# A change to a kernel

A Trainium2 kernel in Tile for eight cores. Each change is traced through the code before it is run; then its result is given, and at the end why.

## The inputs

From the reference program:

~~~python
kernel_name = 'mk_macaron_d1_jaxref_r8_591c04'
~~~

The reference program's inputs, by name, type and shape, before any split over the cores:

~~~text
L0_attn_x: bfloat16 [4, 512, 128]
L0_attn_Wa: bfloat16 [128, 16]
L0_attn_ba: bfloat16 [16]
L0_attn_We: bfloat16 [128, 16]
L0_attn_be: bfloat16 [16]
L0_attn_Wi: bfloat16 [128, 128]
L0_attn_Wo: bfloat16 [128, 128]
L0_attn_Wv: bfloat16 [128, 128]
L0_attn_Wout: bfloat16 [128, 128]
L0_attn_chi: bfloat16 [16]
L0_attn_beta_p: bfloat16 [16]
L0_attn_iv_p: bfloat16 [16]
L0_attn_ov_p: bfloat16 [16]
L0_ffn_gate_w: bfloat16 [128, 8]
L0_ffn_Wg: bfloat16 [8, 128, 256]
L0_ffn_Wu: bfloat16 [8, 128, 256]
L0_ffn_Wd: bfloat16 [8, 256, 128]
~~~

## The kernel

This version passes the check below.

~~~python
from contextlib import ExitStack
import numpy as np
import concourse.bass as bass
import concourse.tile as tile
from concourse import mybir
from concourse.libnrt import (
    PhysicalAddress,
    get_dma_mask_from_physical,
    logical_to_physical_core_id,
    TRN2_NUM_CORES_PER_NODE as NODE,
)
BF = mybir.dt.bfloat16
F16 = mybir.dt.float16
F32 = mybir.dt.float32
ALU = mybir.AluOpType
AF = mybir.ActivationFunctionType
AX = mybir.AxisListType.X
N_ROUNDS = 5
STEP = [16.0 ** -(r + 1) for r in range(N_ROUNDS)]
SAFE = 64.0
def input_shard_spec():
    return {"L0_attn_x": (("core_a", "core_b"), None, None)}
def _consts():
    p = np.arange(128)
    j = p % 16
    c32 = np.zeros((128, 15), np.float32)
    c32[:, 0] = -j * STEP[0]
    c32[:, 1] = STEP[0] - j * STEP[1]
    for r in range(1, N_ROUNDS - 1):
        c32[:, 1 + r] = j * STEP[r] + STEP[r] - j * STEP[r + 1]
    c32[:, 5] = (j + 1) * STEP[-1]
    c32[p, 7 + p // 16] = STEP[-1]
    c16 = np.zeros((128, 3, 128), np.float16)
    c16[:, 0] = (p[:, None] // 16 == p[None, :] // 16)
    for j in p:
        c16[j, 1, j ^ 4] = -1.0 if j % 8 < 4 else 1.0
    for g in range(4):
        c16[p, 2, 16 * g + 4 * g + p // 32] = 1.0
    return c32, c16
def kernel(tc, ins, outs):
    nc = tc.nc
    out = outs[0]
    V, S, T, G = nc.vector, nc.scalar, nc.tensor, nc.gpsimd
    ET = mybir.EngineType
    def route(arm, rank):
        node = arm.logical - arm.logical % 8
        pd = logical_to_physical_core_id((node + rank) % NODE, arm.node_id_4, trn_type="TRN2")
        pa = PhysicalAddress.from_phys(pd, node_id=arm.node_id_4)
        return pa, get_dma_mask_from_physical(arm.pa.phys, pd)
    def peer_send(cc, dst, src, sem):
        n = None
        for arm in tc.SwitchCoreId([ET.Pool], n=4 * NODE):
            pa, mask = route(arm, arm.logical % 8 ^ 1)
            k = bin(mask).count("1")
            assert n in (None, k)
            n = k
            cc.remote_dma(dst, src, remote_sem=sem, pid=pa.pnc, routing_id=pa.rid, dma_engine_mask=mask)
        cc.wait_inc(sem, n, acquire=[dst])
    c32_np, c16_np = _consts()
    c32_d = nc.inline_tensor(c32_np, name="c32")
    c16_d = nc.inline_tensor(c16_np, name="c16")
    with (
        tc.sbuf_pool(name="const", bufs=1) as cp,
        tc.sbuf_pool(name="work", bufs=1) as wp,
        tc.sbuf_pool(name="rot", bufs=3) as rp,
        tc.sbuf_pool(name="probs", bufs=5) as pp,
        tc.psum_pool(name="psB", bufs=1) as pB,
        tc.psum_pool(name="psM", bufs=2) as pM,
        ExitStack() as phase,
    ):
        wrm = cp.tile([128, 512], BF, name="wrm")
        V.memset(wrm[:], 0.0)
        xb = cp.tile([128, 4, 128], BF, name="xb")
        S.preload_act_table_set("natural_log_exp_and_others")
        onesb = cp.tile([128, 128], BF, name="onesb")
        G.memset(onesb[:], 1.0)
        idb = cp.tile([128, 128], BF, name="idb")
        G.affine_select(out=idb[:], in_=onesb[:], pattern=[[-1, 128]], compare_op=ALU.is_equal, fill=0.0,
                        base=0, channel_multiplier=1)
        id16 = cp.tile([128, 128], F16, name="id16")
        G.tensor_copy(id16[:], idb[:])
        id16 = id16[:]
        id32 = cp.tile([128, 128], F32, name="id32")
        G.tensor_copy(id32[:], idb[:])
        id32 = id32[:]
        for arm in tc.SwitchCoreId([ET.SP, ET.Activation], n=4 * NODE):
            for k, eng in ((0, nc.sync), (1, nc.scalar)):
                hf = arm.logical % 2 ^ k
                eng.dma_start(
                    out=xb[:, 2 * k : 2 * k + 2],
                    in_=ins["L0_attn_x"][0, 256 * hf : 256 * hf + 256].rearrange("(p c) d -> p c d", c=2))
        gwb = cp.tile([128, 8], BF, name="gwb")
        nc.sync.dma_start(out=gwb[:], in_=ins["L0_ffn_gate_w"][:, :])
        c32 = cp.tile([128, 15], F32, name="c32s")
        c16 = cp.tile([128, 3, 128], F16, name="c16s")
        wg = cp.tile([128, 8, 256], BF, name="wg")
        wu = cp.tile([128, 8, 256], BF, name="wu")
        wd = cp.tile([128, 8, 2, 128], BF, name="wd")
        def load_experts(q):
            es = slice(4 * q, 4 * q + 4)
            nc.sync.dma_start(out=wg[:, es], in_=ins["L0_ffn_Wg"][es].rearrange("e d i -> d e i"))
            nc.sync.dma_start(out=wu[:, es], in_=ins["L0_ffn_Wu"][es].rearrange("e d i -> d e i"))
            nc.sync.dma_start(out=wd[:, es], in_=ins["L0_ffn_Wd"][es].rearrange("e (p h) d -> p e h d", h=2))
        load_experts(0)
        nc.scalar.dma_start(out=c32[:], in_=c32_d[:, :])
        nc.scalar.dma_start(out=c16[:], in_=c16_d[:, :, :])
        prm = cp.tile([128, 4], BF, name="prm")
        for i, nm in enumerate(["L0_attn_beta_p", "L0_attn_iv_p", "L0_attn_ov_p", "L0_attn_chi"]):
            src = ins[nm][:].unsqueeze(1).unsqueeze(2).to_broadcast([16, 8, 1])
            nc.sync.dma_start(out=prm[:, i : i + 1], in_=src)
        load_experts(1)
        wqk = cp.tile([128, 2, 128], BF, name="wqk")
        nc.sync.dma_start(out=wqk[:, 0], in_=ins["L0_attn_Wi"][:, :])
        nc.sync.dma_start(out=wqk[:, 1], in_=ins["L0_attn_Wo"][:, :])
        wv = cp.tile([128, 160], BF, name="wv")
        nc.sync.dma_start(out=wv[:, 0:128], in_=ins["L0_attn_Wv"][:, :])
        nc.sync.dma_start(out=wv[:, 128:144], in_=ins["L0_attn_We"][:, :])
        nc.sync.dma_start(out=wv[:, 144:160], in_=ins["L0_attn_Wa"][:, :])
        wo = cp.tile([128, 128], BF, name="wo")
        nc.sync.dma_start(out=wo[:], in_=ins["L0_attn_Wout"][:, :])
        bias = cp.tile([128, 32], BF, name="bias")
        nc.sync.dma_start(out=bias[:, 0:16], in_=ins["L0_attn_be"][:].unsqueeze(0).to_broadcast([128, 16]))
        nc.sync.dma_start(out=bias[:, 16:32], in_=ins["L0_attn_ba"][:].unsqueeze(0).to_broadcast([128, 16]))
        ones32 = cp.tile([16, 1], F32, name="ones32")
        G.memset(ones32[:], 1.0)
        blk = c16[:, 0]
        csum = cp.tile([128, 8], F32, name="csum")
        eps = cp.tile([128, 1], F32, name="eps")
        G.memset(eps[:], 1e-5)
        wqkz = cp.tile([128, 2, 16, 32], BF, name="wqkz")
        G.memset(wqkz[:], 0.0)
        va = [wp.tile([128, 2, 16, 10], F16, name=f"va{i}") for i in range(2)]
        for i in range(2):
            G.memset(va[i][:, :, :, 9:10], 1.0)
        affo = wp.tile([128, 2, 8], F32, name="affo")
        xTo = wp.tile([128, 256], F16, name="xTo")
        gath = wp.tile([128, 8, 256], BF, name="gath")
        V.memzero(gath[:])
        with tc.collective(
            replica_groups=[list(range(8))],
            shared_outs=[affo[:], xTo[:], gath[:]],
            sems=5,
        ) as cc, tc.manual_schedule(engines={ET.PE, ET.Activation, ET.DVE, ET.Pool}):
            def warm(n, cols=256):
                wps = pB.tile([128, 512], F32, name="wps", tag="at")
                for _ in range(n):
                    T.matmul(wps[:, 0:cols], lhsT=wrm[:, 0:128], rhs=wrm[:, 0:cols], start=True, stop=True)
            def warm2(n, cols):
                wps = pM.tile([128, 512], F32, name="wps", tag="m")
                for _ in range(n):
                    T.matmul(wps[:, 0:cols], lhsT=wrm[:, 0:128], rhs=wrm[:, 0:cols], start=True, stop=True)
            warm(4, 512)
            def rstd(rs, mv):
                S.activation(out=rs, in_=mv, func=AF.Ln, bias=eps[:])
                S.activation(out=rs, in_=rs, func=AF.Exp, scale=-0.5)
            def ffn(pF, x, nt, idx, nm, tail, pads):
                full = nt == 4
                st = wp.tile([128, nt, 6], F32, name="st" + nm)
                mv = wp.tile([128, nt, 2], F32, name="mv" + nm)
                rs = wp.tile([128, nt], F32, name="rs" + nm)
                xt = wp.tile([128, nt, 128], BF if full else F16, name="xt" + nm)
                n = nt // 2
                raws = [pool.tile([128, n, 128], x.dtype, name="raw", tag=tag) for pool, tag in ((pM, "m"), (pB, "y"))]
                lg = pM.tile([128, 512], F32, name="m", tag="m")
                lgv = lg[:, 0 : 8 * nt].rearrange("p (t e) -> p t e", e=8)
                for g, raw in enumerate(raws):
                    ts = range(n * g, n * g + n)
                    for t in ts:
                        T.transpose(raw[:, t - n * g], x[:, t], idx)
                    for t in ts:
                        V.bn_stats(st[:, t], x[:, t])
                    for t in ts:
                        V.bn_aggr(mv[:, t], st[:, t])
                    S.copy(xt[:, n * g : n * g + n], raw[:])
                    warm(*pads[g])
                if full:
                    T.matmul(lg[:, 32:40], lhsT=onesb[:], rhs=gwb[:], start=True, stop=True)
                    V.tensor_copy(csum[:], lg[:, 32:40])
                for t in range(nt):
                    T.matmul(lgv[:, t], lhsT=xt[:, t], rhs=gwb[:], start=True, stop=True)
                rstd(rs[:], mv[:, :, 1])
                warm(*pads[2])
                z = wp.tile([128, nt, 8], F32, name="z" + nm)
                mx = wp.tile([128, nt], F32, name="mx" + nm)
                aff = wp.tile([128, nt, 8], F32, name="aff" + nm)
                den = wp.tile([128, nt], F32, name="den" + nm)
                bc = lambda a: a.unsqueeze(2).to_broadcast([128, nt, 8])
                V.tensor_tensor(out=z[:], in0=csum[:].unsqueeze(1).to_broadcast([128, nt, 8]),
                                in1=mv[:, :, 0:1].to_broadcast([128, nt, 8]), op=ALU.mult)
                V.tensor_tensor(out=z[:], in0=lgv, in1=z[:], op=ALU.subtract)
                V.tensor_reduce(out=mx[:], in_=z[:], op=ALU.max, axis=AX)
                V.tensor_tensor(out=z[:], in0=z[:], in1=bc(mx[:]), op=ALU.subtract)
                V.tensor_tensor(out=z[:], in0=z[:], in1=bc(rs[:]), op=ALU.mult)
                S.activation(out=aff[:], in_=z[:], func=AF.Exp)
                S.preload_act_table(AF.Silu)
                xn = wp.tile([128, 2, 128], F16, name="xn" + nm)
                xps = pM.tile([128, 2, 128], F16, name="m", tag="m")
                V.tensor_scalar(out=xn[:, 0], in0=x[:, 0], scalar1=mv[:, 0, 0:1], scalar2=rs[:, 0:1],
                                op0=ALU.subtract, op1=ALU.mult)
                T.transpose(xps[:, 0], xn[:, 0], id16)
                V.tensor_scalar(out=xn[:, 1], in0=x[:, 1], scalar1=mv[:, 1, 0:1], scalar2=rs[:, 1:2],
                                op0=ALU.subtract, op1=ALU.mult)
                T.transpose(xps[:, 1], xn[:, 1], id16)
                V.tensor_reduce(out=den[:], in_=aff[:], op=ALU.add, axis=AX)
                V.reciprocal(den[:], den[:])
                x16 = wp.tile([128, 2, 128], F16, name="x16" + nm)
                rep = wp.tile([128, 4, 8, 16], F32, name="rep" + nm)
                if full:
                    def norm_rep(eng, q, n):
                        eng.tensor_tensor(out=rep[:, q : q + n], in0=aff[:, q : q + n].unsqueeze(3).to_broadcast([128, n, 8, 16]),
                                          in1=den[:, q : q + n].unsqueeze(2).unsqueeze(3).to_broadcast([128, n, 8, 16]),
                                          op=ALU.mult)
                    norm_rep(G, 3, 1)
                    V.tensor_copy(x16[:], xps[:])
                    norm_rep(V, 0, 3)
                    aff_raw, aff = aff, wp.tile([128, 2, 8], F32, name="affn" + nm)
                else:
                    V.tensor_tensor(out=aff[:], in0=aff[:], in1=bc(den[:]), op=ALU.mult)
                    peer_send(cc, affo[:], aff[:], cc.sems[2])
                    V.tensor_copy(x16[:], xps[:])
                    V.tensor_copy(rep[:, 0:2], aff[:].unsqueeze(3).to_broadcast([128, 2, 8, 16]))
                y = wp.tile([128, 2, 128, 4], F16, name="y" + nm)
                yw = wp.tile([128, 2, 128, 8], F16, name="yw" + nm)
                gus, yps, hs, sls = {}, {}, {}, {}
                def pe_gu(e, k):
                    if e > 7:
                        return
                    gus[e, k] = pF.tile([128, 2, 256], F32, name="gu", tag=f"gu{k}")
                    for hf in range(2):
                        T.matmul(gus[e, k][:, hf], lhsT=(wg, wu)[k][:, e, hf::2], rhs=x16[:].rearrange("p t n -> p (t n)"),
                                 start=True, stop=True)
                def silu(e):
                    if e > 7:
                        return
                    sls[e] = rp.tile([128, 2, 256], F16, name="sl")
                    S.activation(out=sls[e][:], in_=gus[e, 0][:], func=AF.Silu)
                def mul_h(e):
                    if e > 7:
                        return
                    hs[e] = rp.tile([128, 2, 256], F16, name="h")
                    V.tensor_tensor(out=hs[e][:], in0=sls[e][:], in1=gus[e, 1][:], op=ALU.mult)
                def pe_y(e):
                    if e < 0:
                        return
                    if e % 2 == 0:
                        pool, tag = ((pB, "y"), (pM, "m"), (pB, "at"), (pM, "m"))[e // 2]
                        yps[e // 2] = pool.tile([128, 2, 2, 128], F32, name="yp", tag=tag)
                    for t in range(2):
                        for hf in range(2):
                            T.matmul(yps[e // 2][:, e % 2, t], lhsT=hs[e][:, hf, t * 128 : (t + 1) * 128], rhs=wd[:, e, hf],
                                     start=(hf == 0), stop=(hf == 1))
                def y_out(q, t):
                    S.copy(y[:, t, :, 2 * q : 2 * q + 2].rearrange("p d e -> p e d"), yps[q][:, :, t])
                def y_weigh(q):
                    for t in range(2):
                        V.tensor_tensor(out=yw[:, t, :, 2 * q : 2 * q + 2].rearrange("p d e -> p e d"), in0=yps[q][:, :, t],
                                        in1=w16[:, t, 2 * q : 2 * q + 2].unsqueeze(2).to_broadcast([128, 2, 128]),
                                        op=ALU.mult)
                thr = wp.tile([128, N_ROUNDS], F32, name="thr" + nm)
                bas = wp.tile([128, N_ROUNDS], F32, name="bas" + nm)
                cnt = wp.tile([128, N_ROUNDS], F32, name="cnt" + nm)
                ind16 = wp.tile([128, N_ROUNDS], F16, name="ind16" + nm)
                val = wp.tile([128, 1], F32, name="val" + nm)
                junk = wp.tile([128, 512], BF, name="junk" + nm)
                cst = lambda i: c32[:, i : i + 1]
                def count(r):
                    S.activation(out=junk[:], in_=at[:], func=AF.Sign, bias=thr[:, r : r + 1] if r else cst(0),
                                 accum_out=cnt[:, r : r + 1])
                jt = pM.tile([128, 512], F32, name="m", tag="m")
                tb = jt[:, 16:24]
                def update(r):
                    c1 = cnt[:, r : r + 1]
                    if r + 1 == N_ROUNDS:
                        V.tensor_scalar(out=val[:], in0=c1, scalar1=-257.0, scalar2=bas[:, r : r + 1], op0=ALU.is_ge, op1=ALU.add)
                        T.matmul(tb, lhsT=val[:].to_broadcast([128, 128]), rhs=c32[:, 7:15], start=True, stop=True)
                        return
                    V.tensor_scalar(out=ind16[:, r : r + 1], in0=c1, scalar1=-257.0, scalar2=None, op0=ALU.is_ge)
                    T.matmul(jt[:, r : r + 1], lhsT=blk, rhs=ind16[:, r : r + 1], start=True, stop=True)
                    t1 = thr[:, r + 1 : r + 2]
                    V.scalar_tensor_tensor(out=t1, in0=jt[:, r : r + 1], scalar=-STEP[r], in1=bas[:, r : r + 1] if r else cst(1),
                                           op0=ALU.mult, op1=ALU.add)
                    if r + 2 < N_ROUNDS:
                        G.tensor_tensor(out=bas[:, r + 1 : r + 2], in0=t1, in1=cst(2 + r), op=ALU.add)
                    else:
                        G.tensor_scalar(out=bas[:, r + 1 : r + 2], in0=t1, scalar1=cst(5), scalar2=-1.0 / (16 * STEP[-1]),
                                        op0=ALU.add, op1=ALU.mult)
                w = wp.tile([128, 2, 8], F32, name="w" + nm)
                w16 = wp.tile([128, 2, 8], F16, name="w16" + nm)
                def weights():
                    V.tensor_tensor(out=w[:], in0=aff[:, 0:2], in1=tb[:, 0:8].unsqueeze(1).to_broadcast([128, 2, 8]), op=ALU.is_ge)
                    V.tensor_tensor(out=w16[:], in0=w[:], in1=aff[:, 0:2], op=ALU.mult)
                def step(k):
                    pe_gu(k + 1, 1)
                    pe_y(k - 1)
                    pe_gu(k + 2, 0)
                    silu(k + 1)
                    mul_h(k)
                def aff_T(t):
                    T.transpose(at[:, t], rep[:, t].rearrange("p e j -> p (e j)"), id32)
                def pool_weigh(q):
                    for t in range(2):
                        G.tensor_tensor(out=yw[:, t, :, 2 * q : 2 * q + 2], in0=y[:, t, :, 2 * q : 2 * q + 2],
                                        in1=w16[:, t, 2 * q : 2 * q + 2].unsqueeze(1).to_broadcast([128, 128, 2]), op=ALU.mult)
                pe_gu(0, 0)
                pe_gu(0, 1)
                at = pB.tile([128, 4, 128], F32, name="at", tag="at")
                for t in range(nt):
                    aff_T(t)
                silu(0)
                tail(-1)
                pe_gu(1, 0)
                if full:
                    V.tensor_tensor(out=aff[:], in0=aff_raw[:, 0:2], in1=den[:, 0:2].unsqueeze(2).to_broadcast([128, 2, 8]),
                                    op=ALU.mult)
                else:
                    V.tensor_copy(rep[:, 2:4], affo[:].unsqueeze(3).to_broadcast([128, 2, 8, 16]))
                    for t in range(2):
                        aff_T(2 + t)
                count(0)
                step(0)
                tail(0)
                for k in range(1, 8):
                    r = k - 1
                    if r < N_ROUNDS:
                        update(r)
                        if r + 1 < N_ROUNDS:
                            count(r + 1)
                    step(k)
                    if r == N_ROUNDS - 1:
                        weights()
                    if k in (2, 3):
                        y_out(0, k - 2)
                    if k in (4, 5):
                        y_out(1, k - 4)
                    if k == 5:
                        pool_weigh(0)
                        pool_weigh(1)
                    tail(k)
                pe_y(7)
                acc = [pF.tile([128, 128], F32, name="acc", tag=f"gu{t}") for t in range(2)]
                y_weigh(2)
                for t in range(2):
                    for e in (0, 1, 4, 5, 2, 3):
                        T.matmul(acc[t][:], lhsT=id16, rhs=yw[:, t, :, e], start=(e == 0), stop=False)
                y_weigh(3)
                for t in range(2):
                    for e in (6, 7):
                        T.matmul(acc[t][:], lhsT=id16, rhs=yw[:, t, :, e], start=False, stop=(e == 7))
                return acc
            sg = cp.tile([128, 4], F32, name="sgp")
            gain = cp.tile([128, 1], F32, name="gain")
            ang = cp.tile([128, 2], F32, name="ang")
            cs = cp.tile([128, 2], F32, name="cs")
            rot = cp.tile([128, 2, 128], F16, name="rotm")
            def side(k):
                if k == -1:
                    S.activation(out=sg[:, 0:3], in_=prm[:, 0:3], func=AF.Tanh, scale=0.5)
                    S.activation(out=sg[:, 3:4], in_=prm[:, 3:4], func=AF.Tanh)
                    G.tensor_scalar(out=ang[:, 0:1], in0=sg[:, 0:1], scalar1=-float(np.pi / 2), scalar2=0.0,
                                    op0=ALU.mult, op1=ALU.add)
                    G.tensor_scalar(out=ang[:, 1:2], in0=sg[:, 0:1], scalar1=float(np.pi / 2), scalar2=float(np.pi / 2),
                                    op0=ALU.mult, op1=ALU.add)
                if k == 0:
                    S.activation(out=cs[:], in_=ang[:], func=AF.Sin)
                    G.tensor_scalar(out=sg[:, 1:3], in0=sg[:, 1:3], scalar1=0.5, scalar2=0.5, op0=ALU.mult, op1=ALU.add)
                    G.tensor_mul(gain[:], sg[:, 1:2], sg[:, 2:3])
                    G.tensor_mul(gain[:], gain[:], sg[:, 3:4])
                if k == 1:
                    G.tensor_scalar(out=cs[:], in0=cs[:], scalar1=gain[:], scalar2=0.0, op0=ALU.mult, op1=ALU.add)
                    G.tensor_copy(wqkz[:, :, :, 0:8], wqk[:].rearrange("p a (h i) -> p a h i", i=8))
                if k in (2, 3):
                    q = k - 2
                    G.tensor_scalar(out=rot[:, q], in0=(c16[:, 1], id16)[q], scalar1=cs[:, 1 - q : 2 - q], scalar2=0.0,
                                    op0=ALU.mult, op1=ALU.add)
                if k == 4:
                    G.tensor_tensor(out=rot[:, 0], in0=rot[:, 0], in1=rot[:, 1], op=ALU.add)
                if k == 6:
                    S.preload_act_table_set("natural_log_exp_and_others")
            pF = phase.enter_context(tc.psum_pool(name="psF", bufs=2))
            acc = ffn(pF, xb, 4, idb[:], "f1", side, ((2, 256), (2, 192), (6, 256)))
            x1 = wp.tile([128, 2, 128], F32, name="x1")
            st = wp.tile([128, 2, 6], F32, name="sta")
            mv = wp.tile([128, 2, 2], F32, name="mva")
            rs = wp.tile([128, 2], F32, name="rsa")
            xn = wp.tile([128, 2, 128], F16, name="xna")
            xTt = wp.tile([128, 2, 128], F16, name="xTt")
            xT = xTt[:].rearrange("p t n -> p (t n)")
            for t in range(2):
                V.scalar_tensor_tensor(out=x1[:, t], in0=acc[t][:], scalar=0.5, in1=xb[:, t], op0=ALU.mult, op1=ALU.add)
            for t in range(2):
                V.bn_stats(st[:, t], x1[:, t])
            for t in range(2):
                V.bn_aggr(mv[:, t], st[:, t])
            rstd(rs[:], mv[:, :, 1])
            warm(7, 512)
            xps = [pool.tile([128, 128], F16, name="xps", tag=tag) for pool, tag in ((pM, "m"), (pB, "y"))]
            for t in range(2):
                V.tensor_scalar(out=xn[:, t], in0=x1[:, t], scalar1=mv[:, t, 0:1], scalar2=rs[:, t : t + 1],
                                op0=ALU.subtract, op1=ALU.mult)
                T.transpose(xps[t][:], xn[:, t], id16)
            S.copy(xTt[:, 0], xps[0][:])
            V.tensor_copy(xTt[:, 1], xps[1][:])
            phase.close()
            pA = phase.enter_context(tc.psum_pool(name="psA", bufs=2))
            peer_send(cc, xTo[:], xT, cc.sems[1])
            qT = wp.tile([128, 4, 256], F16, name="qT")
            kT = [wp.tile([128, 4, 256], F16, name=f"kT{i}") for i in range(2)]
            apr = wp.tile([128, 2, 16], F32, name="apr")
            def project(dst, which, src, gs, cpys):
                ps = pM.tile([128, 2, 256], F32, name="m", tag="m")
                for i, g in enumerate(gs):
                    T.matmul(ps[:, i], lhsT=wqkz[:, which, 4 * g : 4 * g + 4].rearrange("p h i -> p (h i)"),
                             rhs=src, start=True, stop=True)
                if len(cpys) == 1:
                    cpys[0](dst[:, gs[0] : gs[0] + 2], ps[:])
                else:
                    for i, g in enumerate(gs):
                        cpys[i](dst[:, g], ps[:, i])
            pvs, ezs = {}, {}
            def values_mm(i, src):
                n = 160 if i == 0 else 144
                ps = pB.tile([128, 512], F32, name="pv", tag="at")
                pvs[i] = pv = ps[:, 0 : 2 * n].rearrange("p (t n) -> p t n", n=n)
                for t in range(2):
                    T.matmul(pv[:, t], lhsT=src[:, t * 128 : (t + 1) * 128], rhs=wv[:, 0:n], start=True, stop=True)
                ezs[i] = ez = wp.tile([128, 2, n - 128], F32, name=f"ez{i}")
                V.tensor_tensor(out=ez[:], in0=pv[:, :, 128:n],
                                in1=bias[:, 0 : n - 128].unsqueeze(1).to_broadcast([128, 2, n - 128]), op=ALU.add)
            def values_gate(i):
                S.activation(out=ezs[i][:], in_=ezs[i][:], func=AF.Exp, scale=-1.0)
            def values_out(i):
                ez, pv = ezs[i], pvs[i]
                V.tensor_scalar(out=ez[:], in0=ez[:], scalar1=1.0, scalar2=None, op0=ALU.add)
                ex = wp.tile([128, 2, 16], F32, name=f"ex{i}")
                V.reciprocal(ex[:], ez[:, :, 0:16])
                for t in range(2):
                    V.tensor_tensor(out=va[i][:, t, :, 0:8],
                                    in0=pv[:, t, 0:128].rearrange("p (h d) -> p h d", d=8),
                                    in1=ex[:, t].unsqueeze(2).to_broadcast([128, 16, 8]), op=ALU.mult)
                G.tensor_copy(va[i][:, :, :, 8], ex[:])
                if i == 0:
                    G.tensor_scalar(out=apr[:], in0=ez[:, :, 16:32], scalar1=1e-8, scalar2=0.0, op0=ALU.mult, op1=ALU.add)
            qk = []
            for pool, tag in ((pM, "m"), (pM, "m"), (pB, "at"), (pB, "y")):
                which, g = len(qk) % 2, len(qk) // 2
                ps = pool.tile([128, 256], F32, name="qk", tag=tag)
                T.matmul(ps[:], lhsT=wqkz[:, which, 4 * g : 4 * g + 4].rearrange("p h i -> p (h i)"), rhs=xT,
                         start=True, stop=True)
                (V.tensor_copy, S.copy)[which]((qT, kT[0])[which][:, g], ps[:])
                qk.append(ps)
            av = pB.tile([128, 2, 16, 16], F32, name="av", tag="y")
            units = [(i, pr) for i in range(2) for pr in range(8)]
            sps = {}
            def scores(u):
                i, pr = units[u]
                sps[u] = sp = pA.tile([128, 2, 2, 256], F32, name="a", tag="a")
                for kt in range(2):
                    for z in range(2):
                        hd = 2 * pr + z
                        g, r = hd // 4, hd % 4
                        rows = slice(32 * r, 32 * r + 32)
                        T.matmul(sp[:, z, kt], lhsT=kT[i][rows, g, kt * 128 : (kt + 1) * 128], rhs=qT[rows, g],
                                 start=True, stop=True, tile_position=(32 * r, 0))
            def attend(u):
                i, pr = units[u]
                pe = pp.tile([128, 2, 2, 256], BF, name="pe")
                S.activation(out=pe[:], in_=sps[u][:], func=AF.Exp, scale=float(1.0 / np.sqrt(8.0)))
                return pe
            def weigh(u, pe):
                i, pr = units[u]
                for z in range(2):
                    hd = 2 * pr + z
                    for kt in range(2):
                        for qt in range(2):
                            T.matmul(av[:, qt, hd, 0:10], lhsT=pe[:, z, kt, qt * 128 : (qt + 1) * 128],
                                     rhs=va[i][:, kt, hd], start=(u == 0 and z == kt == qt == 0), stop=True,
                                     skip_group_check=True)
            sq = wp.tile([128, 3, 4, 256], F16, name="sq")
            nmx = wp.tile([128, 3, 16], F32, name="nmx")
            nm = wp.tile([16, 2], F32, name="nm")
            bad = wp.tile([16, 1], F32, name="bad")
            badi = wp.tile([1, 1], mybir.dt.int32, name="badi")
            def squares(k, src):
                V.tensor_tensor(out=sq[:, k], in0=src[:], in1=src[:], op=ALU.mult)
            def norms(k):
                ps = pM.tile([128, 512], F32, name="m", tag="m")
                nv = ps[:, 0:32].rearrange("p (t h) -> p t h", h=16)
                for t in range(2):
                    for g in range(4):
                        T.matmul(nv[:, t], lhsT=sq[:, k, g, t * 128 : (t + 1) * 128], rhs=c16[:, 2, 16 * g : 16 * g + 16],
                                 start=(g == 0), stop=(g == 3))
                V.tensor_reduce(out=nmx[:, k], in_=nv.rearrange("p t h -> p h t"), op=ALU.max, axis=AX)
            def range_flag():
                V.tensor_tensor(out=nmx[:, 1], in0=nmx[:, 1], in1=nmx[:, 2], op=ALU.max)
                ps = pM.tile([128, 512], F32, name="m", tag="m")
                for k in range(2):
                    T.transpose(ps[0:16, k * 128 : (k + 1) * 128], nmx[:, k], id32)
                V.tensor_reduce(out=nm[:], in_=ps[0:16, 0:256].rearrange("p (k t) -> p k t", k=2), op=ALU.max, axis=AX)
            def range_flag2():
                V.tensor_tensor(out=bad[:], in0=nm[:, 0:1], in1=nm[:, 1:2], op=ALU.mult)
                V.tensor_scalar(out=bad[:], in0=bad[:], scalar1=8.0 * SAFE * SAFE, scalar2=None, op0=ALU.is_le)
                V.tensor_scalar(out=bad[:], in0=bad[:], scalar1=-1.0, scalar2=1.0, op0=ALU.mult, op1=ALU.add)
            def range_flag3():
                ps = pM.tile([128, 512], F32, name="m", tag="m")
                T.matmul(ps[0:1, 0:1], lhsT=bad[:], rhs=ones32[:], start=True, stop=True)
                V.tensor_scalar(out=badi[:], in0=ps[0:1, 0:1], scalar1=0.0, scalar2=None, op0=ALU.is_gt)
            def attend_with_max(av):
                sc = float(1.0 / np.sqrt(8.0))
                av5 = av[:].rearrange("p t (g r) c -> p t g r c", r=4)
                va5 = [v[:].rearrange("p t (g r) c -> p t g r c", r=4) for v in va]
                kg = wp.tile([128, 2, 256], F16, name="kg")
                vg = wp.tile([128, 4, 4, 10], F16, name="vg")
                qm = wp.tile([128, 4, 256], F16, name="qm")
                with tc.For_i(0, 4, 1) as g:
                    one = bass.ds(g, 1)
                    for i in range(2):
                        V.tensor_copy(kg[:, i : i + 1], kT[i][:, one])
                        for kt in range(2):
                            V.tensor_copy(vg[:, 2 * i + kt].unsqueeze(1), va5[i][:, kt, one])
                    for r in range(4):
                        V.tensor_tensor(out=qm[:, r : r + 1], in0=qT[:, one],
                                        in1=c16[:, 2, r : r + 1].unsqueeze(2).to_broadcast([128, 1, 256]), op=ALU.mult)
                    sums = pM.tile([128, 2, 4, 16], F32, name="m3", tag="m")
                    for r in range(4):
                        for qt in range(2):
                            sp = pA.tile([128, 512], F32, name="s2", tag="a")
                            T.matmul(sp[:], lhsT=qm[:, r, qt * 128 : (qt + 1) * 128], rhs=kg[:].rearrange("p i n -> p (i n)"),
                                     start=True, stop=True)
                            mx = rp.tile([128, 1], F32, name="mx")
                            V.tensor_reduce(out=mx[:], in_=sp[:], op=ALU.max, axis=AX, negate=True)
                            V.tensor_scalar(out=mx[:], in0=mx[:], scalar1=sc, scalar2=None, op0=ALU.mult)
                            pq = rp.tile([128, 4, 128], F16, name="pq")
                            S.activation(out=pq[:].rearrange("p k n -> p (k n)"), in_=sp[:], func=AF.Exp, scale=sc, bias=mx[:])
                            tp = pM.tile([128, 4, 128], F16, name="m2", tag="m")
                            for k in range(4):
                                T.transpose(tp[:, k], pq[:, k], id16)
                            pk = rp.tile([128, 4, 128], F16, name="pk")
                            V.tensor_copy(pk[:], tp[:])
                            for k in range(4):
                                T.matmul(sums[:, qt, r, 0:10], lhsT=pk[:, k], rhs=vg[:, k, r],
                                         start=(r == qt == k == 0), stop=True, skip_group_check=True)
                    for qt in range(2):
                        V.tensor_copy(av5[:, qt, one, :, 0:10], sums[:, qt, :, 0:10].unsqueeze(1))
            def fold_wout():
                wop = pM.tile([128, 512], F32, name="m", tag="m")
                T.matmul(wop[:, 0:128], lhsT=rot[:, 0], rhs=wo[:], start=True, stop=True)
                V.tensor_copy(woutp[:], wop[:, 0:128])
            woutp = cp.tile([128, 128], F16, name="woutp")
            scores(0)
            project(qT, 0, xT, (2, 3), (V.tensor_copy,))
            values_mm(0, xT)
            scores(1)
            project(kT[0], 1, xT, (2, 3), (V.tensor_copy,))
            pes = {}
            done = 0
            def warm3(n, cols):
                if u == 4:
                    return
                wps = pB.tile([128, 512], F32, name="wps", tag="at")
                for _ in range(n):
                    T.matmul(wps[:, 0:cols], lhsT=wrm[:, 0:128], rhs=wrm[:, 0:cols], start=True, stop=True)
            for u in range(16):
                pes[u] = attend(u)
                if u < 14:
                    scores(u + 2)
                if u == 0:
                    values_gate(0)
                    values_out(0)
                if u == 5:
                    values_gate(1)
                    values_out(1)
                while u >= 2 and done < u and done < 2 * u - 3:
                    weigh(done, pes[done])
                    done += 1
                if u >= 3:
                    warm3(1, 512)
                if u == 2:
                    project(kT[1], 1, xTo[:], (0, 1), (V.tensor_copy,))
                if u == 3:
                    project(kT[1], 1, xTo[:], (2, 3), (V.tensor_copy,))
                if u == 4:
                    values_mm(1, xTo)
                if u == 4:
                    squares(0, qT)
                    squares(1, kT[0])
                if u == 5:
                    norms(0)
                    squares(2, kT[1])
                if u == 6:
                    norms(1)
                if u == 7:
                    norms(2)
                if u == 8:
                    range_flag()
                if u == 9:
                    range_flag2()
                    fold_wout()
                if u == 10:
                    range_flag3()
                if u == 13:
                    flag = nc.values_load(badi[:], min_val=0, max_val=1)
            weigh(15, pes[15])
            with tc.If(flag > 0, preferred_fallthrough_block=True):
                attend_with_max(av)
            dn = wp.tile([128, 2, 16], F32, name="dn")
            V.tensor_tensor(out=dn[:], in0=apr[:], in1=av[:, :, :, 9], op=ALU.mult)
            V.tensor_tensor(out=dn[:], in0=dn[:], in1=av[:, :, :, 8], op=ALU.add)
            V.reciprocal(dn[:], dn[:])
            o = wp.tile([128, 2, 16, 8], F16, name="o")
            oT = wp.tile([128, 256], F16, name="oT")
            x2 = wp.tile([128, 2, 128], F32, name="x2")
            oTp = [pool.tile([128, 128], F16, name="oTp", tag=tag) for pool, tag in ((pM, "m"), (pB, "at"))]
            for t in range(2):
                V.tensor_tensor(out=o[:, t], in0=av[:, t, :, 0:8], in1=dn[:, t].unsqueeze(2).to_broadcast([128, 16, 8]),
                                op=ALU.mult)
                T.transpose(oTp[t][:], o[:, t].rearrange("p h d -> p (h d)"), id16)
            for t in range(2):
                cols = slice(t * 128, (t + 1) * 128)
                (S.copy, V.tensor_copy)[t](oT[:, cols], oTp[t][:])
                ao = pA.tile([128, 128], F32, name="ao", tag="a")
                T.matmul(ao[:], lhsT=oT[:, cols], rhs=woutp[:], start=True, stop=True)
                V.tensor_tensor(out=x2[:, t], in0=ao[:], in1=x1[:, t], op=ALU.add)
            phase.close()
            pF = phase.enter_context(tc.psum_pool(name="psF2", bufs=2))
            acc = ffn(pF, x2, 2, id32, "f2", lambda k: None, ((1, 128), (3, 128), (7, 256)))
            xf = gath[:, 0]
            for t in range(2):
                V.scalar_tensor_tensor(out=xf[:, t * 128 : (t + 1) * 128], in0=acc[t][:], scalar=0.5, in1=x2[:, t],
                                       op0=ALU.mult, op1=ALU.add)
            n_eng = 8
            for arm in tc.SwitchCoreId([ET.Pool], n=4 * NODE):
                me = arm.logical % 8
                if me == 0:
                    cc.wait_inc(cc.sems[3], 3 * n_eng, acquire=[gath[:, 1:4]])
                    cc.wait_inc(cc.sems[4], 4 * n_eng, acquire=[gath[:, 4:8]])
                else:
                    pa, mask = route(arm, 0)
                    eng = [i for i in range(16) if mask >> i & 1][:n_eng]
                    assert len(eng) == n_eng
                    cc.remote_dma(gath[:, me], xf, remote_sem=cc.sems[3 + me // 4], pid=pa.pnc, routing_id=pa.rid,
                                  dma_engine_mask=sum(1 << i for i in eng))
        for q, eng in ((0, nc.sync), (1, nc.scalar)):
            eng.dma_start(
                out=out[2 * q : 2 * q + 2].rearrange("b (h p c) d -> p (b h) (c d)", h=2, c=2),
                in_=gath[:, 4 * q : 4 * q + 4],
            )
~~~

## The check

Each version is built for the chip and then run in the instruction-level simulator with its race detector on. The run must end, and the outputs must be finite and agree with the reference within bounds. A version can fail by a data race, a semaphore race, a deadlock, NaN or inf, wrong values, a read of memory that it has not written, or a refusal by the build. The simulator fills memory that was never written with NaN and refuses most reads of bytes that still belong to an earlier tile. Tile gives a tile its slot at its first write; tiles of one tag take their slots in the order in which the code first writes them, while other ready work may be reordered; a deadlock over slots is found when the kernel is built. The race detector takes semaphore waits and drains, with what follows from them, as order. Queue order serves between TensorE's matmuls and transposes, except in the row-tile case below; on another engine it does not order a compute instruction's write after an earlier compute instruction's read, whatever the distance. It also counts as data races, when nothing orders them, two engines on one PSUM bank and 32-partition quadrant, reads included; two matmuls from different row tiles of one tiling mode into one bank and quadrant; and two Pool instructions in which different Q7 cores both read or both write the same 16 partitions, the cores being counted from each operand's start partition. A wait on an engine's compute instruction covers its earlier compute instructions. Most reads of SBUF or PSUM bytes last written under another tensor's name are refused, padding included.

## Change 1, to the kernel above

~~~diff
--- before.py
+++ after.py
@@ -34,8 +34,7 @@
     c16[:, 0] = (p[:, None] // 16 == p[None, :] // 16)
     for j in p:
         c16[j, 1, j ^ 4] = -1.0 if j % 8 < 4 else 1.0
-    for g in range(4):
-        c16[p, 2, 16 * g + 4 * g + p // 32] = 1.0
+    c16[p, 2, p // 8] = 1.0
     return c32, c16
 def kernel(tc, ins, outs):
     nc = tc.nc
@@ -127,8 +126,6 @@
         csum = cp.tile([128, 8], F32, name="csum")
         eps = cp.tile([128, 1], F32, name="eps")
         G.memset(eps[:], 1e-5)
-        wqkz = cp.tile([128, 2, 16, 32], BF, name="wqkz")
-        G.memset(wqkz[:], 0.0)
         va = [wp.tile([128, 2, 16, 10], F16, name=f"va{i}") for i in range(2)]
         for i in range(2):
             G.memset(va[i][:, :, :, 9:10], 1.0)
@@ -367,7 +364,6 @@
                     G.tensor_mul(gain[:], gain[:], sg[:, 3:4])
                 if k == 1:
                     G.tensor_scalar(out=cs[:], in0=cs[:], scalar1=gain[:], scalar2=0.0, op0=ALU.mult, op1=ALU.add)
-                    G.tensor_copy(wqkz[:, :, :, 0:8], wqk[:].rearrange("p a (h i) -> p a h i", i=8))
                 if k in (2, 3):
                     q = k - 2
                     G.tensor_scalar(out=rot[:, q], in0=(c16[:, 1], id16)[q], scalar1=cs[:, 1 - q : 2 - q], scalar2=0.0,
@@ -403,23 +399,22 @@
             phase.close()
             pA = phase.enter_context(tc.psum_pool(name="psA", bufs=2))
             peer_send(cc, xTo[:], xT, cc.sems[1])
-            qT = wp.tile([128, 4, 256], F16, name="qT")
-            kT = [wp.tile([128, 4, 256], F16, name=f"kT{i}") for i in range(2)]
+            q16 = wp.tile([128, 256], F16, name="q16")
+            qm = wp.tile([128, 16, 256], F16, name="qm")
+            kT = wp.tile([128, 2, 256], F16, name="kT")
+            heads = c16[:, 2, 0:16]
             apr = wp.tile([128, 2, 16], F32, name="apr")
-            def project(dst, which, src, gs, cpys):
-                ps = pM.tile([128, 2, 256], F32, name="m", tag="m")
-                for i, g in enumerate(gs):
-                    T.matmul(ps[:, i], lhsT=wqkz[:, which, 4 * g : 4 * g + 4].rearrange("p h i -> p (h i)"),
-                             rhs=src, start=True, stop=True)
-                if len(cpys) == 1:
-                    cpys[0](dst[:, gs[0] : gs[0] + 2], ps[:])
-                else:
-                    for i, g in enumerate(gs):
-                        cpys[i](dst[:, g], ps[:, i])
+            def project(pool, tag, which, src):
+                ps = pool.tile([128, 256], F32, name="qk", tag=tag)
+                T.matmul(ps[:], lhsT=wqk[:, which], rhs=src, start=True, stop=True)
+                return ps
+            def mask_heads(src, h, n):
+                V.tensor_tensor(out=qm[:, h : h + n], in0=src[:].unsqueeze(1).to_broadcast([128, n, 256]),
+                                in1=heads[:, h : h + n].unsqueeze(2).to_broadcast([128, n, 256]), op=ALU.mult)
             pvs, ezs = {}, {}
             def values_mm(i, src):
                 n = 160 if i == 0 else 144
-                ps = pB.tile([128, 512], F32, name="pv", tag="at")
+                ps = (pB, pM)[i].tile([128, 512], F32, name="pv", tag=("at", "m")[i])
                 pvs[i] = pv = ps[:, 0 : 2 * n].rearrange("p (t n) -> p t n", n=n)
                 for t in range(2):
                     T.matmul(pv[:, t], lhsT=src[:, t * 128 : (t + 1) * 128], rhs=wv[:, 0:n], start=True, stop=True)
@@ -440,14 +435,13 @@
                 G.tensor_copy(va[i][:, :, :, 8], ex[:])
                 if i == 0:
                     G.tensor_scalar(out=apr[:], in0=ez[:, :, 16:32], scalar1=1e-8, scalar2=0.0, op0=ALU.mult, op1=ALU.add)
-            qk = []
-            for pool, tag in ((pM, "m"), (pM, "m"), (pB, "at"), (pB, "y")):
-                which, g = len(qk) % 2, len(qk) // 2
-                ps = pool.tile([128, 256], F32, name="qk", tag=tag)
-                T.matmul(ps[:], lhsT=wqkz[:, which, 4 * g : 4 * g + 4].rearrange("p h i -> p (h i)"), rhs=xT,
-                         start=True, stop=True)
-                (V.tensor_copy, S.copy)[which]((qT, kT[0])[which][:, g], ps[:])
-                qk.append(ps)
+            qp = project(pB, "at", 0, xT)
+            kp = project(pM, "m", 1, xT)
+            qp2 = project(pM, "m", 0, xT)
+            mask_heads(qp, 0, 2)
+            S.copy(kT[:, 0], kp[:])
+            S.copy(q16[:], qp2[:])
+            mask_heads(q16, 2, 2)
             av = pB.tile([128, 2, 16, 16], F32, name="av", tag="y")
             units = [(i, pr) for i in range(2) for pr in range(8)]
             sps = {}
@@ -455,12 +449,8 @@
                 i, pr = units[u]
                 sps[u] = sp = pA.tile([128, 2, 2, 256], F32, name="a", tag="a")
                 for kt in range(2):
-                    for z in range(2):
-                        hd = 2 * pr + z
-                        g, r = hd // 4, hd % 4
-                        rows = slice(32 * r, 32 * r + 32)
-                        T.matmul(sp[:, z, kt], lhsT=kT[i][rows, g, kt * 128 : (kt + 1) * 128], rhs=qT[rows, g],
-                                 start=True, stop=True, tile_position=(32 * r, 0))
+                    T.matmul(sp[:, kt], lhsT=kT[:, i, kt * 128 : (kt + 1) * 128],
+                             rhs=qm[:, 2 * pr : 2 * pr + 2].rearrange("p h n -> p (h n)"), start=True, stop=True)
             def attend(u):
                 i, pr = units[u]
                 pe = pp.tile([128, 2, 2, 256], BF, name="pe")
@@ -472,24 +462,23 @@
                     hd = 2 * pr + z
                     for kt in range(2):
                         for qt in range(2):
-                            T.matmul(av[:, qt, hd, 0:10], lhsT=pe[:, z, kt, qt * 128 : (qt + 1) * 128],
+                            T.matmul(av[:, qt, hd, 0:10], lhsT=pe[:, kt, z, qt * 128 : (qt + 1) * 128],
                                      rhs=va[i][:, kt, hd], start=(u == 0 and z == kt == qt == 0), stop=True,
                                      skip_group_check=True)
-            sq = wp.tile([128, 3, 4, 256], F16, name="sq")
+            sq = wp.tile([128, 3, 256], F16, name="sq")
             nmx = wp.tile([128, 3, 16], F32, name="nmx")
             nm = wp.tile([16, 2], F32, name="nm")
             bad = wp.tile([16, 1], F32, name="bad")
             badi = wp.tile([1, 1], mybir.dt.int32, name="badi")
             def squares(k, src):
-                V.tensor_tensor(out=sq[:, k], in0=src[:], in1=src[:], op=ALU.mult)
-            def norms(k):
+                V.tensor_tensor(out=sq[:, k], in0=src, in1=src, op=ALU.mult)
+            def norms():
                 ps = pM.tile([128, 512], F32, name="m", tag="m")
-                nv = ps[:, 0:32].rearrange("p (t h) -> p t h", h=16)
-                for t in range(2):
-                    for g in range(4):
-                        T.matmul(nv[:, t], lhsT=sq[:, k, g, t * 128 : (t + 1) * 128], rhs=c16[:, 2, 16 * g : 16 * g + 16],
-                                 start=(g == 0), stop=(g == 3))
-                V.tensor_reduce(out=nmx[:, k], in_=nv.rearrange("p t h -> p h t"), op=ALU.max, axis=AX)
+                nv = ps[:, 0:96].rearrange("p (k t h) -> p k t h", k=3, t=2)
+                for k in range(3):
+                    for t in range(2):
+                        T.matmul(nv[:, k, t], lhsT=sq[:, k, t * 128 : (t + 1) * 128], rhs=heads, start=True, stop=True)
+                V.tensor_reduce(out=nmx[:], in_=nv.rearrange("p k t h -> p k h t"), op=ALU.max, axis=AX)
             def range_flag():
                 V.tensor_tensor(out=nmx[:, 1], in0=nmx[:, 1], in1=nmx[:, 2], op=ALU.max)
                 ps = pM.tile([128, 512], F32, name="m", tag="m")
@@ -508,23 +497,20 @@
                 sc = float(1.0 / np.sqrt(8.0))
                 av5 = av[:].rearrange("p t (g r) c -> p t g r c", r=4)
                 va5 = [v[:].rearrange("p t (g r) c -> p t g r c", r=4) for v in va]
-                kg = wp.tile([128, 2, 256], F16, name="kg")
                 vg = wp.tile([128, 4, 4, 10], F16, name="vg")
-                qm = wp.tile([128, 4, 256], F16, name="qm")
+                qg = wp.tile([128, 4, 256], F16, name="qg")
+                qm4 = qm[:].rearrange("p (g r) n -> p g r n", r=4)
                 with tc.For_i(0, 4, 1) as g:
                     one = bass.ds(g, 1)
                     for i in range(2):
-                        V.tensor_copy(kg[:, i : i + 1], kT[i][:, one])
                         for kt in range(2):
                             V.tensor_copy(vg[:, 2 * i + kt].unsqueeze(1), va5[i][:, kt, one])
-                    for r in range(4):
-                        V.tensor_tensor(out=qm[:, r : r + 1], in0=qT[:, one],
-                                        in1=c16[:, 2, r : r + 1].unsqueeze(2).to_broadcast([128, 1, 256]), op=ALU.mult)
+                    V.tensor_copy(qg[:].unsqueeze(1), qm4[:, one])
                     sums = pM.tile([128, 2, 4, 16], F32, name="m3", tag="m")
                     for r in range(4):
                         for qt in range(2):
                             sp = pA.tile([128, 512], F32, name="s2", tag="a")
-                            T.matmul(sp[:], lhsT=qm[:, r, qt * 128 : (qt + 1) * 128], rhs=kg[:].rearrange("p i n -> p (i n)"),
+                            T.matmul(sp[:], lhsT=qg[:, r, qt * 128 : (qt + 1) * 128], rhs=kT[:].rearrange("p i n -> p (i n)"),
                                      start=True, stop=True)
                             mx = rp.tile([128, 1], F32, name="mx")
                             V.tensor_reduce(out=mx[:], in_=sp[:], op=ALU.max, axis=AX, negate=True)
@@ -545,81 +531,77 @@
                 wop = pM.tile([128, 512], F32, name="m", tag="m")
                 T.matmul(wop[:, 0:128], lhsT=rot[:, 0], rhs=wo[:], start=True, stop=True)
                 V.tensor_copy(woutp[:], wop[:, 0:128])
+            dn = wp.tile([128, 2, 16], F32, name="dn")
+            o = wp.tile([128, 2, 16, 8], F16, name="o")
+            def finish(h0, h1):
+                d = dn[:, :, h0:h1]
+                V.tensor_tensor(out=d, in0=apr[:, :, h0:h1], in1=av[:, :, h0:h1, 9], op=ALU.mult)
+                V.tensor_tensor(out=d, in0=d, in1=av[:, :, h0:h1, 8], op=ALU.add)
+                V.reciprocal(d, d)
+                for t in range(2):
+                    V.tensor_tensor(out=o[:, t, h0:h1], in0=av[:, t, h0:h1, 0:8],
+                                    in1=d[:, t].unsqueeze(2).to_broadcast([128, h1 - h0, 8]), op=ALU.mult)
             woutp = cp.tile([128, 128], F16, name="woutp")
             scores(0)
-            project(qT, 0, xT, (2, 3), (V.tensor_copy,))
             values_mm(0, xT)
+            mask_heads(q16, 4, 2)
             scores(1)
-            project(kT[0], 1, xT, (2, 3), (V.tensor_copy,))
             pes = {}
             done = 0
-            def warm3(n, cols):
-                if u == 4:
-                    return
-                wps = pB.tile([128, 512], F32, name="wps", tag="at")
-                for _ in range(n):
-                    T.matmul(wps[:, 0:cols], lhsT=wrm[:, 0:128], rhs=wrm[:, 0:cols], start=True, stop=True)
             for u in range(16):
                 pes[u] = attend(u)
                 if u < 14:
                     scores(u + 2)
                 if u == 0:
-                    values_gate(0)
-                    values_out(0)
-                if u == 5:
-                    values_gate(1)
-                    values_out(1)
+                    mask_heads(q16, 6, 2)
                 while u >= 2 and done < u and done < 2 * u - 3:
                     weigh(done, pes[done])
                     done += 1
-                if u >= 3:
-                    warm3(1, 512)
+                if u == 1:
+                    values_gate(0)
+                    values_out(0)
+                    mask_heads(q16, 8, 4)
                 if u == 2:
-                    project(kT[1], 1, xTo[:], (0, 1), (V.tensor_copy,))
+                    kp = project(pM, "m", 1, xTo[:])
+                    V.tensor_copy(kT[:, 1], kp[:])
+                    mask_heads(q16, 12, 4)
                 if u == 3:
-                    project(kT[1], 1, xTo[:], (2, 3), (V.tensor_copy,))
+                    values_mm(1, xTo)
+                    for k, src in enumerate((q16[:], kT[:, 0], kT[:, 1])):
+                        squares(k, src)
                 if u == 4:
-                    values_mm(1, xTo)
-                if u == 4:
-                    squares(0, qT)
-                    squares(1, kT[0])
+                    values_gate(1)
+                    values_out(1)
                 if u == 5:
-                    norms(0)
-                    squares(2, kT[1])
+                    norms()
                 if u == 6:
-                    norms(1)
+                    range_flag()
                 if u == 7:
-                    norms(2)
-                if u == 8:
-                    range_flag()
-                if u == 9:
                     range_flag2()
                     fold_wout()
-                if u == 10:
+                if u == 8:
                     range_flag3()
                 if u == 13:
                     flag = nc.values_load(badi[:], min_val=0, max_val=1)
+            finish(0, 14)
             weigh(15, pes[15])
+            finish(14, 16)
             with tc.If(flag > 0, preferred_fallthrough_block=True):
                 attend_with_max(av)
-            dn = wp.tile([128, 2, 16], F32, name="dn")
-            V.tensor_tensor(out=dn[:], in0=apr[:], in1=av[:, :, :, 9], op=ALU.mult)
-            V.tensor_tensor(out=dn[:], in0=dn[:], in1=av[:, :, :, 8], op=ALU.add)
-            V.reciprocal(dn[:], dn[:])
-            o = wp.tile([128, 2, 16, 8], F16, name="o")
+                finish(0, 16)
             oT = wp.tile([128, 256], F16, name="oT")
             x2 = wp.tile([128, 2, 128], F32, name="x2")
             oTp = [pool.tile([128, 128], F16, name="oTp", tag=tag) for pool, tag in ((pM, "m"), (pB, "at"))]
-            for t in range(2):
-                V.tensor_tensor(out=o[:, t], in0=av[:, t, :, 0:8], in1=dn[:, t].unsqueeze(2).to_broadcast([128, 16, 8]),
-                                op=ALU.mult)
+            ao = []
+            for t in range(2):
                 T.transpose(oTp[t][:], o[:, t].rearrange("p h d -> p (h d)"), id16)
             for t in range(2):
                 cols = slice(t * 128, (t + 1) * 128)
                 (S.copy, V.tensor_copy)[t](oT[:, cols], oTp[t][:])
-                ao = pA.tile([128, 128], F32, name="ao", tag="a")
-                T.matmul(ao[:], lhsT=oT[:, cols], rhs=woutp[:], start=True, stop=True)
-                V.tensor_tensor(out=x2[:, t], in0=ao[:], in1=x1[:, t], op=ALU.add)
+                ao.append(pA.tile([128, 128], F32, name="ao", tag="a"))
+                T.matmul(ao[t][:], lhsT=oT[:, cols], rhs=woutp[:], start=True, stop=True)
+            for t in range(2):
+                V.tensor_tensor(out=x2[:, t], in0=ao[t][:], in1=x1[:, t], op=ALU.add)
             phase.close()
             pF = phase.enter_context(tc.psum_pool(name="psF2", bufs=2))
             acc = ffn(pF, x2, 2, id32, "f2", lambda k: None, ((1, 128), (3, 128), (7, 256)))
~~~

### Trace

1. The diff, in order.
- `_consts`: plane 2 of `c16` becomes `c16[p, 2, p // 8] = 1.0`, a [128,16] head mask.
- `wqkz`, its memset and the Pool copy in `side(1)` go.
- `qT` and list `kT` become `q16` [128,256], `qm` [128,16,256] and `kT` [128,2,256], all F16. `project` takes pool and tag; `mask_heads` is new; `values_mm(1)` moves to pM "m".
- The `qk` loop becomes `qp` (pB "at"), `kp` and `qp2` (pM "m").
- `scores` uses two full-array matmuls with no `tile_position`; `weigh` indexes `pe[:, kt, z]`.
- `squares`, `norms`, and the fallback's `qg`/`qm4` follow the new layout.
- `finish(h0, h1)` replaces the tail arithmetic. `warm3` goes, steps move to other trips, and `ao` becomes a list of two.

2. Mask and projection. `lhsT=wqk[:, which]` is [128,128] BF against `xT` F16, the dtype pair `wqkz` had. The removed copy read columns as `(h i)` with i=8, so output partition p is head p//8, which `c16[p, 2, p // 8]` marks. `wqk` is filled by two DMAs under its own name, and PE becomes its reader directly, which Tile tracks. Is another reader of plane 2 left on the old layout? Only `heads` and the fallback used it, and the fallback's use is deleted. Plane 1, used by `rot`, is untouched.

3. Score shapes. `sp[:, kt]` is [128,2,256] F32, that is 512 columns or 2 KiB; the tile is 4 KiB over two banks, so each kt fills exactly one bank. The rhs `qm[:, 2 * pr : 2 * pr + 2]` flattens to 512. The output is written as a two-dimensional free pattern beside a flat rhs of equal count and order. The 512-column limit holds. Whether the builder insists on equal rank is not in the printed lines; the pattern itself is contiguous. Contraction over 128 partitions, with `qm` zero outside its head, gives q·k for that head. The result order is (kt, z, q); `attend` copies the whole shape into `pe`, and `pe[:, kt, z, ...]` matches it.

4. Is every `qm` slice written before its scores? Heads 0-1 come from `mask_heads(qp, 0, 2)` and 2-3 from `q16`, both before `scores(0)`. Heads 4-5 precede `scores(1)`, and `scores(2)` at u=0 needs them. Heads 6-7 are written at u=0 after `scores(2)`; `scores(3)` comes at u=1. Heads 8-11 at u=1 serve `scores(4)` at u=2 and `scores(5)` at u=3. Heads 12-15 at u=2 serve `scores(6)` at u=4 and `scores(7)` at u=5. `scores(8)` at u=6 restarts pr=0 with `kT[:, 1]`, copied at u=2. No trip runs ahead of its writer.

5. Operands of `mask_heads`: for `qp` one PSUM tensor and one SBUF tensor, later two SBUF tensors starting at partition 0; output F16 to SBUF. At most one PSUM input, as the Trainium skill's PSUM page requires of VectorE.

6. Slots. pA holds 2×2 banks, pB 2, pM 2: eight in all.
- "at": the `warm(7, 512)` tile, then `qp`, whose only reader is `mask_heads(qp, 0, 2)`, then pv0 in `values_mm(0)`. On DVE that mask precedes pv0's add, so PE gets the slot. pv0 is last read in `values_out(0)` at u=1; the next "at" tile is `oTp[1]` at the end.
- "m": `xps[0]`, `kp`, `qp2`, then `kp` of u=2, pv1 at u=3 and norms at u=5. `kp` and `qp2` are read by `S.copy(kT[:, 0], kp[:])` and `S.copy(q16[:], qp2[:])`, queued before any later "m" write. pv1 is held to `values_out(1)` at u=4; the u=2 `kp` is freed by its V copy in the same trip. Later tiles at u=5, 6, 7, 8 are each read in their own trip.
- "y": `xps[1]` is read by `V.tensor_copy(xTt[:, 1], ...)` before the first `weigh`.
- "a": both `ao` tiles live together, with two slots and nothing else live after `attend(15)`.
No cycle appears.

7. The probs pool: at u=2, done goes 0 to 1; at u=3 the bound 3 lets `weigh(1)` and `weigh(2)` go; at u=4 `weigh(3)`. Counted in code order, live `pe` tiles peak at three of five. At u=2 `weigh(0)` needs `va[0]`, made by `values_out(0)` at u=1; column 8 comes from the Pool copy, queued behind `peer_send`. Each core sends before it waits, so no cross-core ring of waits closes. `va[1]` is ready at u=4, while `weigh(8)` comes at u=9.

8. Does `finish(0, 14)` read unfinished heads? At u=15 the while loop ends with done = 15, so units 0-14 are weighed. Unit 14 is i=1, pr=6, heads 12 and 13. Only unit 15, heads 14 and 15, is open. `av` is one bank, 2·16·16·4 = 2048 bytes, and `weigh(15)` writes it after DVE reads begin. Is that a bank conflict? Both go through the tile `av`, and Tile orders two engines on one bank of a tensor, so `weigh(15)` waits for the reads and `finish(14, 16)` waits for it. Accumulation is unharmed: reads leave has_written alone, and only u=0's first matmul has `start`. The read columns 0:10 are all written.

9. The fallback. `attend_with_max(av)` rewrites `av`, then `finish(0, 16)` redoes `dn` and `o` inside the If, under names first written outside it. `qm4[:, one]` is [128,1,4,256] and `qg[:].unsqueeze(1)` matches. The matmul's lhsT is [128,128] and rhs is [128,512] in key order i·256+n; `vg` index 2i+kt agrees with k over four 128-blocks. `pA` "a" slots are free by then. When the flag is 0, `o` holds the earlier result.

10. The range flag. `sq` is [128,3,256]; `q16`, `kT[:, 0]` and `kT[:, 1]` are all written before u=3. `norms` makes six matmuls into 96 disjoint columns, each `start=True`; nothing accumulates across them, so cleared bits do no harm. `nmx` [128,3,16] is reduced over t. `range_flag` reads k = 0, 1, 2 as before. `badi` is written at u=8, ahead of the load at u=13.

11. Removed blocks. `warm3` fed no reader. The `wqkz` copy ordered `wqk` for Pool only, and its reader moved with it. Removing row tiles takes away the row-tile same-bank hazard. `va`, `apr` and the remaining Pool operations all start at partition 0 over 128 partitions, so cores keep their own rows. SBUF use falls: `qm` adds 8 KiB, while `qT`, `kT`, `wqkz`, `sq` and `kg` shrink by more.

12. Weighing. No line gives wrong values, an unwritten read or a cycle. The riskiest new access is the DVE read of `av` in `finish(0, 14)` beside `weigh(15)`; the shared tile name closes it through bank-level dependencies, and head 13 being finished by unit 14 closes the values. The remaining doubt is a build check on the 3-D matmul output `sp[:, kt]`. The forecast is a pass.

Verdict before the run: it passes the check (chance of passing: 84 in 100).

### Result

The version passed the check.

## Why change 1 passed

A near version read memory that it had not written, or went out of bounds:

~~~text
concourse.bass_interp.WorkerFailure: Worker process crashed during simulation: 1 (exit code 1), 2 (exit code 1), 3 (exit code 1), 4 (exit code 1), 5 (exit code 1), 6 (exit code 1), 7 (exit code 1), 8 (exit code 1)
Worker 1 raised RuntimeError: Attempt to read data for sbuf tensor qm_2029 (id: 81) accessed memory that's uninitialized
(The other workers' errors are in this exception's `raised`, and on stderr.)
~~~

From that version to this one:

~~~diff
--- before.py
+++ after.py
@@ -553,4 +553,6 @@
                 if u < 14:
                     scores(u + 2)
+                if u == 0:
+                    mask_heads(q16, 6, 2)
                 while u >= 2 and done < u and done < 2 * u - 3:
                     weigh(done, pes[done])
@@ -559,5 +561,4 @@
                     values_gate(0)
                     values_out(0)
-                    mask_heads(q16, 6, 2)
                     mask_heads(q16, 8, 4)
                 if u == 2:
~~~

The easiest place to break is the order in which `qm` is filled against the score matmuls that read it. Each trip of the loop with `u < 14` issues `scores(u + 2)` near its top, so the heads of unit u + 2 must be masked earlier in the code. `scores(3)` is issued at u = 1 and reads `qm[:, 6:8]`. The line that keeps this right is `mask_heads(q16, 6, 2)` under `if u == 0`, after `scores(2)` and before the next trip.

The near version made that call under `if u == 1`, below `scores(u + 2)` of the same trip. Its message, "sbuf tensor qm_2029 ... accessed memory that's uninitialized", names the tensor but no instruction; by the diff the reader is `scores(3)`, the only unit whose heads that move made late. The rule follows from the code and the message: Tile derives dependencies from the order in which accesses are written, so a write further down makes the writer wait for the reader and never the reverse. It is the same on every schedule.

The other slices hold too: heads 8 to 11 are written at u = 1, with the same narrow margin, for `scores(4)` at u = 2, and heads 12 to 15 at u = 2 for `scores(6)` at u = 4. From `scores(8)` the masked queries are reused, with `kT[:, 1]` copied at u = 2.

On a chip. No chip run of this version is shown, and a pass in the simulator leaves that open.

The trace in hindsight. The forecast was right. Step 4 decided it: it put heads 6-7 "at u=0 after `scores(2)`" with `scores(3)` at u = 1, which is the exact margin the near version lost. Two details are loose, and neither decides the result: step 2 does not name the old `norms`, which also read plane 2 and now reads it through `heads`, and step 11's "over 128 partitions" misses `G.memset(ones32[:], 1.0)`, which covers 16 partitions from partition 0. Recounted: `qm` is 16 · 256 · 2 = 8192 bytes per partition, while SBUF over the changed tiles falls by 4096 bytes per partition; the PSUM banks are 4 + 2 + 2 = 8; counted in code order, at most three `pe` tiles live; unit 14 holds heads 12 and 13. Step 12 named `finish(0, 14)` as the riskiest access rather than the mask order, though step 4 had closed that. The pass settles step 3's doubt about the rank of `sp[:, kt]`. The fallback under `flag > 0` is not shown to have run.

To carry over. When a buffer is filled piece by piece inside a software-pipelined loop under Tile, check for each trip that every slice read by the look-ahead call is written earlier in the code, since a write placed lower in the same trip comes too late.
